# Re-slotted miscellaneous job table, and start-up work for batch 0 redistributed among the DMA queue, the Vector engine and GpSimd

A Trainium2 kernel in raw Bass, reviewed for correctness before it was run.

## The reference

~~~python
import numpy as np
import jax
import jax.numpy as jnp
def _softmax(x, axis=-1):
    return jax.nn.softmax(x, axis=axis)
def _gelu(x):
    return jax.nn.gelu(x, approximate=True)
def _silu(x):
    return jax.nn.silu(x)
def _sigmoid(x):
    return jax.nn.sigmoid(x)
def _layernorm(x, axis=-1, eps=1e-05):
    m = jnp.mean(x, axis=axis, keepdims=True)
    v = jnp.var(x, axis=axis, keepdims=True)
    return (x - m) / jnp.sqrt(v + eps)
def _scatter_add(tgt, idx, src, axis=0):
    return tgt.at[idx].add(src)
def _segment_sum(src, seg, n):
    return jax.ops.segment_sum(src, seg, n)
kernel_name = 'mk_seq_preln_d1_jaxref_r4_cc7249'
def setup_inputs(seed: int=0):
    np.random.seed(seed)
    _w = jnp.asarray
    def _L0_attn_setup():
        import jax, jax.numpy as jnp
        import numpy as np
        NEG = -1000000000.0
        def _attention(x, Wq, bq, Wk, bk, Wv, bv, Wo, num_heads=16):
            B, N, E = x.shape
            H = num_heads
            D = E // H
            scale = D ** (-0.5)
            q = (jnp.einsum('bne,fe->bnf', x, Wq) + bq).reshape(B, N, H, D).transpose(0, 2, 1, 3)
            k = (jnp.einsum('bne,fe->bnf', x, Wk) + bk).reshape(B, N, H, D).transpose(0, 2, 1, 3)
            v = (jnp.einsum('bne,fe->bnf', x, Wv) + bv).reshape(B, N, H, D).transpose(0, 2, 1, 3)
            scores = jnp.einsum('bhqd,bhkd->bhqk', q, k) * scale
            scores = scores.at[:, :, 0, -1].set(NEG)
            scores = scores.at[:, :, -1, 0].set(NEG)
            weights = jax.nn.softmax(scores, axis=-1)
            out = jnp.einsum('bhqk,bhkd->bhqd', weights, v)
            out = out.transpose(0, 2, 1, 3).reshape(B, N, E)
            return jnp.einsum('bne,fe->bnf', out, Wo)
        key = jax.random.key(seed)
        ks = jax.random.split(key, 8)
        B, N, E = (4, 512, 256)
        s = E ** (-0.5)
        return {'x': jax.random.normal(ks[0], (B, N, E), jnp.float32), 'Wq': jax.random.normal(ks[1], (E, E), jnp.float32) * s, 'bq': jax.random.normal(ks[2], (E,), jnp.float32) * 0.02, 'Wk': jax.random.normal(ks[3], (E, E), jnp.float32) * s, 'bk': jax.random.normal(ks[4], (E,), jnp.float32) * 0.02, 'Wv': jax.random.normal(ks[5], (E, E), jnp.float32) * s, 'bv': jax.random.normal(ks[6], (E,), jnp.float32) * 0.02, 'Wo': jax.random.normal(ks[7], (E, E), jnp.float32) * s}
    _L0_attn_in = _L0_attn_setup()
    def _L0_ffn_setup():
        import jax, jax.numpy as jnp
        import numpy as np
        B, T, D, E, FF, K = (4, 256, 256, 8, 512, 2)
        SINKHORN_ITERS = 3
        def _sinkhorn(log_alpha, iters=SINKHORN_ITERS):
            for _ in range(iters):
                log_alpha = log_alpha - jax.nn.logsumexp(log_alpha, axis=-1, keepdims=True)
                log_alpha = log_alpha - jax.nn.logsumexp(log_alpha, axis=-2, keepdims=True)
            gates = jnp.exp(log_alpha)
            return gates / (jnp.sum(gates, axis=-1, keepdims=True) + 1e-08)
        key = jax.random.key(seed)
        ks = jax.random.split(key, 7)
        scale = 0.02
        return {'x': jax.random.normal(ks[0], (B, T, D), dtype=jnp.float32), 'router_w': jax.random.normal(ks[1], (E, D), dtype=jnp.float32) * scale, 'router_b': jnp.zeros((E,), dtype=jnp.float32), 'temperature': jnp.ones((1,), dtype=jnp.float32) * 0.5, 'wg': jax.random.normal(ks[2], (E, D, FF), dtype=jnp.float32) * scale, 'wp': jax.random.normal(ks[3], (E, D, FF), dtype=jnp.float32) * scale, 'wo': jax.random.normal(ks[4], (E, FF, D), dtype=jnp.float32) * scale}
    _L0_ffn_in = _L0_ffn_setup()
    _d = {'L0_attn_x': _L0_attn_in['x'], 'L0_attn_Wq': _L0_attn_in['Wq'], 'L0_attn_bq': _L0_attn_in['bq'], 'L0_attn_Wk': _L0_attn_in['Wk'], 'L0_attn_bk': _L0_attn_in['bk'], 'L0_attn_Wv': _L0_attn_in['Wv'], 'L0_attn_bv': _L0_attn_in['bv'], 'L0_attn_Wo': _L0_attn_in['Wo'], 'L0_ffn_router_w': _L0_ffn_in['router_w'], 'L0_ffn_router_b': _L0_ffn_in['router_b'], 'L0_ffn_temperature': _L0_ffn_in['temperature'], 'L0_ffn_wg': _L0_ffn_in['wg'], 'L0_ffn_wp': _L0_ffn_in['wp'], 'L0_ffn_wo': _L0_ffn_in['wo']}
    _x0 = _d['L0_attn_x']
    _d['L0_attn_x'] = jax.random.normal(jax.random.fold_in(jax.random.key(seed), 1), (16, 512, 256), dtype=_x0.dtype)
    del _x0
    return _d
def reference(L0_attn_x, L0_attn_Wq, L0_attn_bq, L0_attn_Wk, L0_attn_bk, L0_attn_Wv, L0_attn_bv, L0_attn_Wo, L0_ffn_router_w, L0_ffn_router_b, L0_ffn_temperature, L0_ffn_wg, L0_ffn_wp, L0_ffn_wo):
    def _L0_attn_ref(x, Wq, bq, Wk, bk, Wv, bv, Wo):
        import jax, jax.numpy as jnp
        import numpy as np
        NEG = -1000000000.0
        def _attention(x, Wq, bq, Wk, bk, Wv, bv, Wo, num_heads=16):
            B, N, E = x.shape
            H = num_heads
            D = E // H
            scale = D ** (-0.5)
            q = (jnp.einsum('bne,fe->bnf', x, Wq) + bq).reshape(B, N, H, D).transpose(0, 2, 1, 3)
            k = (jnp.einsum('bne,fe->bnf', x, Wk) + bk).reshape(B, N, H, D).transpose(0, 2, 1, 3)
            v = (jnp.einsum('bne,fe->bnf', x, Wv) + bv).reshape(B, N, H, D).transpose(0, 2, 1, 3)
            scores = jnp.einsum('bhqd,bhkd->bhqk', q, k) * scale
            scores = scores.at[:, :, 0, -1].set(NEG)
            scores = scores.at[:, :, -1, 0].set(NEG)
            weights = jax.nn.softmax(scores, axis=-1)
            out = jnp.einsum('bhqk,bhkd->bhqd', weights, v)
            out = out.transpose(0, 2, 1, 3).reshape(B, N, E)
            return jnp.einsum('bne,fe->bnf', out, Wo)
        return _attention(x, Wq, bq, Wk, bk, Wv, bv, Wo, num_heads=16)
    def _L0_ffn_ref(x, router_w, router_b, temperature, wg, wp, wo):
        import jax, jax.numpy as jnp
        import numpy as np
        B, T, D, E, FF, K = (4, 256, 256, 8, 512, 2)
        SINKHORN_ITERS = 3
        def _sinkhorn(log_alpha, iters=SINKHORN_ITERS):
            for _ in range(iters):
                log_alpha = log_alpha - jax.nn.logsumexp(log_alpha, axis=-1, keepdims=True)
                log_alpha = log_alpha - jax.nn.logsumexp(log_alpha, axis=-2, keepdims=True)
            gates = jnp.exp(log_alpha)
            return gates / (jnp.sum(gates, axis=-1, keepdims=True) + 1e-08)
        temp = jnp.maximum(temperature, 0.1)
        scores = (jnp.einsum('btd,ed->bte', x, router_w) + router_b) / temp
        gates = _sinkhorn(scores)
        topk_vals, topk_idx = jax.lax.top_k(gates, K)
        topk_gates = topk_vals / (jnp.sum(topk_vals, axis=-1, keepdims=True) + 1e-08)
        g = jax.nn.relu(jnp.einsum('btd,edf->btef', x, wg))
        p = jnp.einsum('btd,edf->btef', x, wp)
        all_out = jnp.einsum('btef,efd->bted', g * p, wo)
        gathered = jnp.take_along_axis(all_out, topk_idx[..., None], axis=2)
        expert_out = jnp.sum(gathered * topk_gates[..., None], axis=2)
        return x + expert_out
    x = L0_attn_x
    x = x + _L0_attn_ref(_layernorm(x, axis=-1), L0_attn_Wq, L0_attn_bq, L0_attn_Wk, L0_attn_bk, L0_attn_Wv, L0_attn_bv, L0_attn_Wo)
    x = x + _L0_ffn_ref(_layernorm(x, axis=-1), L0_ffn_router_w, L0_ffn_router_b, L0_ffn_temperature, L0_ffn_wg, L0_ffn_wp, L0_ffn_wo)
    return x
_drawn_inputs = setup_inputs
def setup_inputs(seed=0):
    import zlib
    import numpy as np
    out = dict(_drawn_inputs(seed))
    spreads = {'L0_ffn_router_b': (0.0, 0.8)}
    factors = {'L0_attn_bq': 8.0,
     'L0_attn_bk': 8.0,
     'L0_attn_bv': 2.841,
     'L0_ffn_router_w': 5.429,
     'L0_ffn_wg': 5.77,
     'L0_ffn_wp': 4.767,
     'L0_ffn_wo': 4.764}
    for name, (base, spread) in spreads.items():
        noise = np.random.default_rng([zlib.crc32(name.encode()), seed]).standard_normal(out[name].shape)
        drawn = base * np.exp(spread * noise) if base else spread * noise
        out[name] = jnp.asarray(drawn.astype(out[name].dtype))
    for name, factor in factors.items():
        out[name] = (out[name] * factor).astype(out[name].dtype)
    return out
~~~

## The kernel before

This version passed the check below.

Parts that the change does not touch are left out, as marked.

~~~python
from contextlib import ExitStack
import concourse.bass as bass
from concourse import mybir
ALU = mybir.AluOpType
ACT = mybir.ActivationFunctionType
AX_X = mybir.AxisListType.X
F32 = mybir.dt.float32
U32 = mybir.dt.uint32
BF16 = mybir.dt.bfloat16
P = 128
NEG = -1.0e9
LN_EPS = 1e-5
Q_PART = (0, 0, 1, 0, 2, 1)
K_PART = (0, 1, 0, 2, 0, 1)
PAIRS = len(Q_PART)
MISC = [
    ("q_proj", 1, 0, "act", "cur", (0, 1, 3, 4)),
    ("max_rows", 3, 1, "act", "prev", (3,)),
    ("xn_cols", 0, 1, "act", "routed", (6,)),
    ("xn_cols", 1, 0, "act", "routed", (7,)),
    ("router", 0, 1, "dve", "routed", (10, 11)),
    ("k_proj", 1, 0, "act", "cur", (11, 12, 13, 15)),
    ("out_rows", 1, 1, "dve", "prev", (14,)),
    ("v_proj", 0, 0, "dve", "cur", (19, 20, 21, 23)),
    ("col_sums", 0, 1, "act", "routed", (22,)),
    ("max_rows", 0, 1, "act", "cur", (25,)),
    ("out_rows", 2, 1, "dve", "prev", (28,)),
    ("v_proj", 1, 0, "dve", "cur", (29, 31, 32, 33)),
    ("col_sums", 1, 1, "act", "routed", (33,)),
    ("x_cols", 0, 1, "act", "next", (35,)),
    ("x_cols", 1, 0, "act", "next", (37,)),
    ("out_rows", 3, 1, "dve", "prev", (38,)),
    ("max_rows", 1, 1, "act", "cur", (41,)),
    ("q_proj", 0, 0, "act", "next", (40, 41, 42, 43)),
    ("col_sums", 2, 1, "act", "routed", (44,)),
    ("att_cols", 0, 1, "act", "prev", (47,)),
    ("k_proj", 0, 0, "act", "next", (46, 47, 48, 49)),
    ("att_cols", 1, 1, "act", "prev", (50,)),
    ("max_rows", 2, 1, "act", "cur", (53,)),
    ("ranks", 0, 1, "dve", "routed", (55,)),
    ("att_out", 0, 0, "dve", "prev", (54, 55, 56, 57)),
    ("att_out", 1, 1, "dve", "prev", (58, 59, 60, 61)),
    ("out_rows", 0, 0, "dve", "cur", (60,)),
]
def same_batch(arg):
    return arg < 3
def present(b, who):
    return {"cur": b < 16, "prev": 0 < b < 17, "next": b < 15, "routed": b > 1}[who]
def bank_of(name, arg):
    return next(bank for n, a, bank, _, _, _ in MISC if (n, a) == (name, arg))
def jobs_before(b, name, arg):
    n = 0
    for other, a, bank, _, who, _ in MISC:
        if (other, a) == (name, arg):
            return n
        if bank == bank_of(name, arg) and present(b, who):
            n += 1
    raise ValueError(name)
def jobs_in(b, bank):
    return sum(1 for _, _, bk, _, who, _ in MISC if bk == bank and present(b, who))
def filled(b, name, arg):
    bank = bank_of(name, arg)
    if isinstance(b, int):
        return sum(jobs_in(i, bank) for i in range(b)) + jobs_before(b, name, arg) + 1
    ahead = jobs_in(0, bank) + jobs_in(1, bank) - 2 * jobs_in(2, bank)
    return b * jobs_in(2, bank) + (ahead + jobs_before(2, name, arg) + 1)
def build(nc, x, Wq, bq, Wk, bk, Wv, bv, Wo, router_w, router_b, temperature, wg, wp, wo, out, dbg=None):
    B, N, E = x.shape
    H, D = 16, E // 16
    NE, _, FF = wg.shape
    KT = E // P
    TT = N // P
    GROUPS, GH = 4, 4
    STEP = GH * TT
    UNITS = GROUPS * STEP
    QROWS = PAIRS * D
    MASK_ROW = QROWS
    MAX_ROW = QROWS + 2
    SROWS = MAX_ROW + 3
    K_LAST, K_FIRST, MINUS, Q_FIRST, Q_LAST = range(5)
    BATCH_TILES = B * TT
    SCALE = float(D) ** -0.5
    J = BATCH_TILES
    TOP = 2
    REGION = B * N + P
    MIN_TILES = TOP * B * N // P
    NT = (TOP * B * N + NE * (P - 1)) // P
    ROW = E + 2
    ITERS = 3
    IOTAS = 9
    ROUTE_START = 13
    PERIOD = 11
    FT = FF // P
    assert out.shape[0] == B * N + P
    assert (B, TT, KT, H) == (16, 4, 2, 16) and NE * KT == B
    with ExitStack() as ctx:
        def sb(name, shape, dt):
            return ctx.enter_context(nc.sbuf_tensor(name, shape, dt))
        def psum(name, shape, dt):
            return ctx.enter_context(nc.psum_tensor(name, shape, dt))
        def sem(name):
            return ctx.enter_context(nc.semaphore(name))
# ... lines 103 to 190 left out
        slots_d = nc.dram_tensor("slots_scratch", (NE * REGION + (NT - MIN_TILES + 1) * P, ROW), F32, kind="Internal").ap()
        passed = sem("passed")
        w_loaded = sem("w_loaded")
        small_loaded = sem("small_loaded")
        const_set = sem("const_set")
        edge_set = sem("edge_set")
        edges_placed = sem("edges_placed")
        ident_set = sem("ident_set")
        w_turned = sem("w_turned")
        w_copied = sem("w_copied")
        bias_scaled = sem("bias_scaled")
        x_loaded = sem("x_loaded")
        xres_loaded = sem("xres_loaded")
        ln_stats = [sem("ln1_stats"), sem("ln2_stats")]
        ln_mean = [sem("ln1_mean"), sem("ln2_mean")]
        ln_varp = [sem("ln1_varp"), sem("ln2_varp")]
        ln_rstd = [sem("ln1_rstd"), sem("ln2_rstd")]
        ln_done = [sem("ln1_done"), sem("ln2_done")]
        s1_full, s1_read = sem("s1_full"), sem("s1_read")
        s2_full, exp_done = sem("s2_full"), sem("exp_done")
        pv_part = sem("pv_part")
        o_read = sem("o_read")
        rden_set = sem("rden_set")
        job_full = [sem("job_full0"), sem("job_full1")]
        job_read = [sem("job_read0"), sem("job_read1")]
        split_step = sem("split_step")
        parts_set = [sem("parts_set0"), sem("parts_set1")]
        msplit_step = sem("msplit_step")
        mhigh_set = sem("mhigh_set")
        mparts_set = sem("mparts_set")
        stack_placed = [sem(f"stack_placed{g}") for g in range(GROUPS)]
        max_placed = [sem(f"max_placed{g}") for g in range(GROUPS)]
        base_set = sem("base_set")
        base_stored = sem("base_stored")
        tinv_set = sem("tinv_set")
        less_row_max, row_exp_set = sem("less_row_max"), sem("row_exp_set")
        row_sum_set, row_log_set = sem("row_sum_set"), sem("row_log_set")
        part_max_set, col_max_set = sem("part_max_set"), sem("col_max_set")
        col_log_set, col_inv_set = sem("col_log_set"), sem("col_inv_set")
        less_col_max, col_exp_set = sem("less_col_max"), sem("col_exp_set")
        balanced, gates_set = sem("balanced"), sem("gates_set")
        route_const = sem("route_const")
        iota_set = sem("iota_set")
        route_chain = sem("route_chain")
        dve_chain = sem("dve_chain")
        sel_set = sem("sel_set")
        slotf_set = sem("slotf_set")
        table_set = sem("table_set")
        pads_set = sem("pads_set")
        pad_placed = sem("pad_placed")
        beyond_placed = sem("beyond_placed")
# ... lines 242 to 285 left out
        def _(pe):
# ... lines 287 to 290 left out
            for m in range(4):
                for e in range(KT):
                    n = 2 * m + e
                    if n >= 2:
                        pe.wait_ge(w_copied, n - 1)
                    for f in range(2):
                        last = nc.tensor.transpose(s1[:, n % 2, f * P:(f + 1) * P],
                                                   wnat[:, m, f, e * P:(e + 1) * P], ident[:, :])
                    last.then_inc(w_turned, 1)
            pe.wait_ge(small_loaded, 16 * 12)
            pe.wait_ge(w_copied, 7)
            for e in range(KT):
                last = nc.tensor.transpose(s1[:, 0, e * NE:(e + 1) * NE], rw[:, e * P:(e + 1) * P], ident[0:NE, 0:NE])
            last.then_inc(w_turned, 1)
            pe.wait_ge(w_copied, 9)
            def job(b, name, arg, piece, pieces):
                bank = bank_of(name, arg)
# ... lines 308 to 340 left out
                elif name == "att_cols":
                    wait_other(pe, job_read, b, "out_rows", 3, bank)
                    for t in range(TT):
                        last = nc.tensor.transpose(o[:, t * P:(t + 1) * P], att[:, t, arg * P:(arg + 1) * P], ident[:, :])
# ... lines 345 to 429 left out
            for qk in range(2):
                w = (wqT, wkT)[qk]
                pe.wait_ge(w_copied, 11)
                for e in range(KT):
                    last = mm(misc[:, qk, :], w[:, e, 0:P], xc[:, e, :], e == 0, e == KT - 1)
                last.then_inc(w_turned, 1)
            pe.wait_ge(w_copied, 13)
            over_batches(pe, body)
            tile_g, tile_p, tile_hT, tile_y, tile_t = s1[:, 0, :], s1[:, 1, :], s2[:, 0, :], s2[:, 1, 0:E], s1[:, 2, 0:KT * P]
# ... lines 439 to 490 left out
        def _(act):
# ... lines 492 to 494 left out
            for m in range(4):
                for e in range(KT):
# ... lines 497 to 504 left out
                    else:
                        last = copy(dst, src)
                    last.then_inc(w_copied, 1)
            act.wait_ge(w_turned, 9)
            copy(rwT[:, :, :], s1[:, 0, 0:KT * NE].rearrange("p (k n) -> p k n", k=KT)).then_inc(w_copied, 1)
            act.wait_ge(small_loaded, 16 * 12)
            act.mul(bias[:, :, 0], bias[:, :, 0], SCALE).then_inc(bias_scaled, 1)
            act.wait_ge(bias_scaled, 1)
            for e in range(KT):
                act.wait_ge(w_turned, 10 + e)
                copy(xc[:, e, :], s1[:, e, :]).then_inc(w_copied, 1)
            def project_out(qk, m, src, dst):
                scale = SCALE if qk == 0 else 1.0
                return nc.scalar.activation(dst, src, ACT.Identity, bias=bias[:, m, qk:qk + 1], scale=scale)
            for qk in range(2):
                act.wait_ge(w_turned, 12 + qk)
                project_out(qk, 0, misc[:, qk, :], qk32[:, qk, 0, :])
                project_out(qk, 0, misc[:, qk, :], parts[:, 0, qk, 0, :]).then_inc(w_copied, 1)
            def job(b, name, arg):
                bank = bank_of(name, arg)
# ... lines 525 to 531 left out
                elif name in ("q_proj", "k_proj"):
                    qk = 0 if name == "q_proj" else 1
                    n = b if arg else b + 1
                    wait(act, parts_set[arg], 2 * n)
                    project_out(qk, arg, src, qk32[:, qk, arg, :])
                    for g in (2 * arg, 2 * arg + 1):
# ... lines 538 to 564 left out
            def outputs(b, g):
# ... lines 566 to 570 left out
                if is_reg(n) or n > 0:
                    wait(act, job_full[bank_of("out_rows", pg)], filled(it, "out_rows", pg))
                copy(o32[:, :], pv[:, :]).then_inc(o_read, 1)
            def route(n, at):
# ... lines 575 to 623 left out
        def _(dve):
            nc.vector.memset(vau[:, :, :, D:2 * D], 1.0).then_inc(const_set, 1)
            nc.vector.memset(nhalf[:, :], -0.5).then_inc(const_set, 1)
            tt, ts, red = nc.vector.tensor_tensor, nc.vector.tensor_scalar, nc.vector.tensor_reduce
            def along(a):
# ... lines 629 to 631 left out
            def ln_statistics(which, src, b, tiles):
                if 0 in tiles:
                    wait(dve, ln_done[which], b * TT)
                for t in tiles:
                    nc.vector.bn_stats(stats[:, which, t, :], src[:, t, :]).then_inc(ln_stats[which], 1)
            def ln_means(which, b):
                for t in range(TT):
                    wait_apart(dve, ln_stats[which], b * TT + t + 1)
                    nc.vector.bn_aggr(mv[:, which, t, :], stats[:, which, t, :]).then_inc(ln_mean[which], 1)
            def ln_apply(which, dst, src, b, tiles):
                dve.wait_ge(ln_rstd[which], b + 1)
                for t in tiles:
                    nc.vector.tensor_scalar(dst[:, t, :], src[:, t, :], mv[:, which, t, 0:1], rstd[:, which, t:t + 1],
                                            ALU.subtract, ALU.mult).then_inc(ln_done[which], 1)
            def job(b, name, arg):
                bank = bank_of(name, arg)
# ... lines 648 to 656 left out
                elif name == "out_rows":
# ... lines 658 to 660 left out
                    if is_reg(b) or b > 1 or (arg, b) not in ((0, 0),):
                        wait(dve, job_read[bank_of("out_rows", pa)], filled(it, "out_rows", pa))
                    nc.vector.reciprocal(rden[:, :, :], rows[:, :, :, D]).then_inc(rden_set, 1)
                    dve.wait_ge(rden_set, bb * GROUPS + arg + 1)
                    if arg == 0 and (is_reg(bb) or bb > 0):
# ... lines 666 to 686 left out
            ROUTE_LINKS = 31
            def route(n, at):
# ... lines 689 to 701 left out
                if at == PERIOD * ITERS + 1:
# ... lines 703 to 705 left out
                    link(nc.vector.scalar_tensor_tensor(out=col_log[:, :], in0=col_sum[:, 1, :], scalar=-1.0,
                                                        in1=col_log[:, :], op0=ALU.add, op1=ALU.add))
                    tt(sc[:, :, :], sc[:, :, :], per_expert(col_log[:, :]), ALU.subtract).then_inc(balanced, 1)
                if 0 <= it < ITERS:
                    done = n * ITERS + it + 1
                    if at % PERIOD == 0:
                        link(red(row_red[:, :], sc[:, :, :], AX_X, ALU.max))
                        tt(sc[:, :, :], sc[:, :, :], along(row_red[:, :]), ALU.subtract).then_inc(less_row_max, 1)
                    if at % PERIOD == 2:
                        dve.wait_ge(row_exp_set, done)
# ... lines 716 to 721 left out
                    if at % PERIOD == 6:
                        dve.wait_ge(col_max_set, done)
                        tt(sc[:, :, :], sc[:, :, :], per_expert(col_red[:, 1, :]), ALU.subtract).then_inc(less_col_max, 1)
                if at == 18:
                    wait(dve, srow_placed[1], 16 * TT * n)
                    nc.vector.tensor_copy(srow[:, 1, :, 0:E], srow[:, 0, :, 0:E]).then_inc(srow_set, 1)
                if at == 36:
                    dve.wait_ge(gates_set, n + 1)
# ... lines 730 to 745 left out
                if at == 40:
                    tt(chosen[:, 0:TT, :], sel[:, 0, :, :], sel[:, 1, :, :], ALU.add).then_inc(sel_set, 1)
                if at == 41:
                    link(tt(row_red[:, :], topv[:, 0, :], topv[:, 1, :], ALU.add))
# ... lines 750 to 754 left out
                if at == 44:
# ... lines 756 to 758 left out
                    link(red(posf[:, :, :], sel[:, :, :, :], AX_X, ALU.add))
                    nc.vector.tensor_copy(sidx[:, :, :], posf[:, :, :]).then_inc(srow_set, 1)
                    assert routed[0] == ROUTE_LINKS
            def maxima(b, g, s):
# ... lines 763 to 765 left out
                dve.wait_ge(s1_full, n + 1)
                nc.vector.tensor_reduce(mx[:, g % 2, s % TT, s // TT:s // TT + 1], s1[:, s1_bank(g * STEP + s), :], AX_X, ALU.max)\
                    .then_inc(s1_read, 1)
            def body(b):
                for step in range(GROUPS):
                    for s in range(STEP):
                        if here(b, "cur"):
                            maxima(b, step, s)
                        at = (step, s)
                        if here(b, "next"):
                            if at == (0, 5):
                                dve.wait_ge(x_loaded, 16 * (b + 2))
                            if at in ((0, 5), (0, 7)):
                                ln_statistics(0, xin, b + 1, ((0, 1) if s == 5 else (2, 3)))
                            if at == (0, 9):
                                ln_means(0, b + 1)
                            if at in ((1, 2), (1, 5)):
                                ln_apply(0, xin, xin, b + 1, ((0, 1) if s == 2 else (2, 3)))
                        if here(b, "prev"):
                            if at in ((3, 11), (3, 15)):
                                i = (s - 11) // 4
                                wait(dve, job_read[bank_of("att_out", i)], filled(b, "att_out", i))
                                ln_statistics(1, xres, b - 1, (2 * i, 2 * i + 1))
                        if here(b, "routed"):
                            if at == (0, 0):
                                ln_means(1, b - 2)
                            if at == (0, 2):
                                if is_reg(b) or b > 2:
                                    dve.wait_ge(srow_placed[0], 16 * TT * (b - 2))
                                    dve.wait_ge(base_set, b - 2)
                                    wait(dve, job_full[bank_of("xn_cols", 1)], filled(b - 1, "xn_cols", 1))
                                ln_apply(1, xn, xres, b - 2, range(TT))
                        if here(b, "routed"):
                            route(b - 2, STEP * step + s)
                        for name, arg in emptied(b, STEP * step + s, "dve"):
                            job(b, name, arg)
            dve.wait_ge(small_loaded, 16 * 12)
            dve.wait_ge(x_loaded, 16)
            ln_statistics(0, xin, 0, range(TT))
            ln_means(0, 0)
            ln_apply(0, xin, xin, 0, range(TT))
            ts(tinv[:, :], tmp1[:, :], 0.1, None, ALU.max).then_inc(tinv_set, 1)
            dve.wait_ge(tinv_set, 1)
            nc.vector.reciprocal(tinv[:, :], tinv[:, :]).then_inc(tinv_set, 1)
            dve.wait_ge(tinv_set, 2)
            dve.wait_ge(iota_set, IOTAS)
            over_batches(dve, body)
            count = [0]
            def link(ins):
                count[0] += 1
                ins.then_inc(dve_chain, 1)
                dve.wait_ge(dve_chain, count[0])
            wait(dve, job_read[bank_of("ranks", 0)], filled(B + 1, "ranks", 0))
            nc.vector.tensor_copy(padu[:, :], next_slot[0:1, :]).then_inc(pads_set, 1)
            n_e = count1[:, :]
            link(tt(n_e, next_slot[0:1, :], regoff[0:1, :], ALU.subtract))
            link(tt(cmp1, n_e.unsqueeze(2).broadcast_to([1, NE, J]), kk[:, :].unsqueeze(1).broadcast_to([1, NE, J]),
                    ALU.is_gt))
            link(red(tiles[:, 0, :], cmp1, AX_X, ALU.add))
            link(nc.vector.tensor_tensor_scan(tiles[:, 1, :], ones[0:1, 0:NE], tiles[:, 0, :], 0.0, ALU.mult, ALU.add))
            over_e = [1, NT, NE]
            link(tt(cmp2, ti[:, :].unsqueeze(2).broadcast_to(over_e), tiles[:, 1, :].unsqueeze(1).broadcast_to(over_e),
                    ALU.is_ge))
            link(tt(cmp3, cmp2, tiles[:, 0, :].unsqueeze(1).broadcast_to(over_e), ALU.mult))
            link(red(tabf[:, 0, :], cmp2, AX_X, ALU.add))
            link(red(tabf[:, 1, :], cmp3, AX_X, ALU.add))
            link(tt(tabf[:, 1, :], ti[:, :], tabf[:, 1, :], ALU.subtract))
            link(ts(tabf[:, 1, :], tabf[:, 1, :], float(P), None, ALU.mult))
            link(ts(tabf[:, 2, :], tabf[:, 0, :], float(REGION), None, ALU.mult))
            link(tt(tabf[:, 1, :], tabf[:, 1, :], tabf[:, 2, :], ALU.add))
            link(ts(tabf[:, 0, :], tabf[:, 0, :], float(NE - 1), None, ALU.min))
            link(nc.vector.tensor_copy(tabu[:, 1, :], tabf[:, 0, :]))
            nc.vector.tensor_copy(tabu[:, 0, :], tabf[:, 1, :]).then_inc(table_set, 1)
            def turn_out(i):
                dve.wait_ge(tinT_full, i + 1)
                nc.vector.tensor_copy(meta[:, 0, :], tin[:, E:E + 2]).then_inc(meta_taken, 1)
                nc.vector.tensor_copy(tinT[:, :, :], s1[:, 2, 0:KT * P].rearrange("p (k n) -> p k n", k=KT))\
                    .then_inc(tinT_read, 1)
            def tile(i, first=False, last=False):
                if not last:
                    dve.wait_ge(p_full, i + 1)
                    dve.wait_ge(g_read, i + 1)
                    wait(dve, hT_full, i)
                    tt(hsb[:, :], gsb[:, :], s1[:, 1, :], ALU.mult).then_inc(h_set, 1)
                    if is_reg(i) or i < NT - 1:
                        turn_out(i + 1)
                if not first:
                    dve.wait_ge(y_full, i)
                    wait(dve, y_added, 16 * (i - 1))
                    nc.vector.tensor_copy(yidx[:, :], meta[:, 2, 0:1]).then_inc(y_read_meta, 1)
                    ts(ysb[:, :], s2[:, 1, 0:E], meta[:, 2, 1:2], None, ALU.mult).then_inc(y_read, 1)
                    dve.wait_ge(y_read, i)
                if not last:
                    nc.vector.tensor_copy(meta[:, 2, :], meta[:, 1, :]).then_inc(meta_step, 1)
                    dve.wait_ge(meta_step, 2 * i + 2)
                    if is_reg(i) or i < NT - 1:
                        dve.wait_ge(meta_taken, i + 2)
                        nc.vector.tensor_copy(meta[:, 1, :], meta[:, 0, :]).then_inc(meta_step, 1)
                        dve.wait_ge(meta_step, 2 * i + 3)
            turn_out(0)
            dve.wait_ge(meta_taken, 1)
            nc.vector.tensor_copy(meta[:, 1, :], meta[:, 0, :]).then_inc(meta_step, 1)
            dve.wait_ge(meta_step, 1)
            tile(0, first=True)
# ... lines 870 to 875 left out
        def _(pool):
            nc.gpsimd.memset(ident[:, :], 0.0).then_inc(ident_set, 1)
            pool.wait_ge(ident_set, 1)
            nc.gpsimd.affine_select(out=ident[:, :], in_=ident[:, :], compare_op=ALU.not_equal, fill=1.0, base=0,
                                    pattern=[[-1, P]], channel_multiplier=1).then_inc(ident_set, 1)
            pool.wait_ge(ident_set, 2)
            nc.gpsimd.tensor_copy(identb[:, :], ident[:, :]).then_inc(ident_set, 1)
            nc.gpsimd.memset(edge[:, :, :], 0.0).then_inc(edge_set, 1)
            pool.wait_ge(edge_set, 1)
            nc.gpsimd.memset(edge[:, K_LAST, N - 1:N], 1.0).then_inc(edge_set, 1)
            nc.gpsimd.memset(edge[:, K_FIRST, 0:1], 1.0).then_inc(edge_set, 1)
# ... lines 887 to 889 left out
            def rsqrt(which, b):
                wait_apart(pool, ln_mean[which], TT * (b + 1))
                nc.gpsimd.tensor_scalar(varp[:, which, :], mv[:, which, :, 1], LN_EPS, None, ALU.add)\
                    .then_inc(ln_varp[which], 1)
                wait_apart(pool, ln_varp[which], b + 1)
                nc.gpsimd.tensor_tensor(rstd[:, which, :], varp[:, which, :], nhalf[:, :], ALU.pow)\
                    .then_inc(ln_rstd[which], 1)
            def split_rest(value, hi, mid, lo, left, step_sem, done, n):
                nc.gpsimd.tensor_tensor(left, value, hi, ALU.subtract).then_inc(step_sem, 1)
                wait_apart(pool, step_sem, 2 * n + 1)
                nc.gpsimd.tensor_copy(mid, left).then_inc(step_sem, 1)
                wait_apart(pool, step_sem, 2 * n + 2)
                nc.gpsimd.tensor_tensor(lo, left, mid, ALU.subtract).then_inc(done, 1)
            def split_qk(b, m, qk):
                n = 4 * b + 2 * m + qk
                if is_reg(n) or n > 0:
                    if qk == 1:
                        wait_apart(pool, parts_set[m], 2 * b + 1)
                    elif m == 1:
                        wait_apart(pool, parts_set[0], 2 * b + 2)
                    else:
                        wait_apart(pool, parts_set[1], 2 * b)
                hi, mid, lo = (parts[:, m, qk, i, :] for i in range(3))
                split_rest(qk32[:, qk, m, :], hi, mid, lo, rest[:, :], split_step, parts_set[m], n)
            def split_max(b, g):
                n = GROUPS * b + g
                value = mx[:, g % 2, :, :]
                hi, mid, lo = (mxparts[:, g % 2, :, i, :] for i in range(3))
                if is_reg(n) or n > 1:
                    pg, it = {0: (2, b - 1), 1: (3, b), 2: (0, b), 3: (1, b)}[g]
                    wait_apart(pool, job_full[bank_of("max_rows", pg)], filled(it, "max_rows", pg))
                wait_apart(pool, mparts_set, n)
                wait_apart(pool, s1_read, b * UNITS + STEP * (g + 1))
                nc.gpsimd.tensor_copy(hi, value).then_inc(mhigh_set, 1)
                wait_apart(pool, mhigh_set, n + 1)
                split_rest(value, hi, mid, lo, mxleft[:, :, :], msplit_step, mparts_set, n)
            pool.wait_ge(const_set, 2)
            rsqrt(0, 0)
            for qk in range(2):
                pool.wait_ge(w_copied, 12 + qk)
                split_qk(0, 0, qk)
            def scatter(n, c):
                if c == 0 or not is_reg(n):
                    wait_apart(pool, srow_set, 4 * (n + 1))
                for t in range(TT):
                    nc.gpsimd.indirect_dma_start(slots_d, bass.IndirectOffsetOnAxis(ap=sidx[:, c, t:t + 1], axis=0),
                                                 srow[:, c, t, :], None).then_inc(srow_placed[c], 16)
            def body(b):
                for at in range(GROUPS * STEP):
                    if at == 0 and here(b, "prev"):
                        split_max(b - 1, 3)
                    if at == 1 and here(b, "routed"):
                        rsqrt(1, b - 2)
                    if at == 4 and here(b, "routed"):
                        wait_apart(pool, ln_done[1], TT * (b - 1))
                        nc.gpsimd.tensor_tensor(xres[:, :, :], xres[:, :, :], xn[:, :, :], ALU.add).then_inc(base_set, 1)
                    if at in (6, 19) and here(b, "cur"):
                        qk, name = ((0, "q_proj"), (1, "k_proj"))[(at - 6) // 13]
                        wait_apart(pool, job_read[bank_of(name, 1)], filled(b, name, 1))
                        split_qk(b, 1, qk)
                    if at == 13 and here(b, "next"):
                        rsqrt(0, b + 1)
                    if at in (18, 29, 40) and here(b, "routed"):
                        it = (at - ROUTE_START) // PERIOD
                        wait_apart(pool, part_max_set, (b - 2) * ITERS + it + 1)
                        nc.gpsimd.partition_all_reduce(col_red[:, 1, :], col_red[:, 0, :], P, bass.bass_isa.ReduceOp.max)\
                            .then_inc(col_max_set, 1)
                    if at in (22, 33, 49) and here(b, "cur"):
                        split_max(b, at // STEP - 1)
                    if at in (46, 51) and here(b, "next"):
                        qk, name = ((0, "q_proj"), (1, "k_proj"))[(at - 46) // 5]
                        wait_apart(pool, job_read[bank_of(name, 0)], filled(b, name, 0))
                        split_qk(b + 1, 0, qk)
                    if at == 57 and here(b, "routed"):
                        scatter(b - 2, 0)
# ... lines 965 to 967 left out
            nc.gpsimd.memset(padrow[:, :], 0.0).then_inc(route_const, 1)
            pool.wait_ge(route_const, 2)
            nc.gpsimd.affine_select(out=lower[:, :], in_=ones[:, :], compare_op=ALU.is_gt, fill=0.0, base=0,
                                    pattern=[[1, P]], channel_multiplier=-1).then_inc(route_const, 1)
            nc.gpsimd.memset(chosen[:, :, :], 0.0).then_inc(route_const, 1)
            for o, pattern, base, mult in (
                    (srow[:, 0, :, E], [[P, TT]], -N, 1), (srow[:, 1, :, E], [[P, TT]], -N, 1),
                    (next_slot[:, :], [[REGION, NE]], 0, 0), (rev[:, :], [[-1, NE]], NE, 0),
                    (regoff[:, :], [[REGION, NE]], 0, 0), (pidx[:, :], [[1, 1]], 0, 1),
                    (kk[:, :], [[P, J]], 0, 0), (ti[:, :], [[1, NT]], 0, 0),
                    (padrow[:, E:E + 1], [[1, 1]], B * N, 1)):
                nc.gpsimd.iota(o, pattern=pattern, base=base, channel_multiplier=mult,
                                  allow_small_or_imprecise_dtypes=True).then_inc(iota_set, 1)
            over_batches(pool, body)
            scatter(B - 1, 1)
            def add(i):
                wait_apart(pool, y_read, i + 1)
                wait_apart(pool, y_read_meta, i + 1)
                wait_apart(pool, y_added, 16 * i)
                nc.gpsimd.indirect_dma_start(out, bass.IndirectOffsetOnAxis(ap=yidx[:, :], axis=0), ysb[:, :], None,
                                             compute_op=ALU.add).then_inc(y_added, 16)
            pool.wait_ge(base_stored, 16 * (B + 1))
            add(0)
            with pool.Fori(1, NT) as i:
                add(i)
            pool.wait_ge(y_added, 16 * NT)
        @block.sync
        def _(sp):
            def rows(t, b):
                return t[bass.ds(b * N, N), :].rearrange("(t p) e -> p t e", p=P)
            x_flat = x.rearrange("b n e -> (b n) e")
            for m, w in enumerate((Wq, Wk, Wv, Wo)):
                sp.dma_start(wnat[:, m, :, :], w.rearrange("(f p) e -> p f e", p=P)).then_inc(w_loaded, 16)
            sp.dma_start(xin[:, :, :], rows(x_flat, 0)).then_inc(x_loaded, 16)
            for qk, bb in enumerate((bq, bk)):
                for q in range(4):
                    src = bb[q * 64:(q + 1) * 64].rearrange("(h d o) -> d h o", h=GH, o=1)
                    with nc.allow_non_contiguous_dma("64 single biases"):
                        sp.dma_start(bias[64 * (q % 2):64 * (q % 2) + 64, q // 2, qk:qk + 1], src)\
                            .then_inc(small_loaded, 16)
            sp.dma_start(rw[:, :], router_w).then_inc(small_loaded, 16)
            with nc.allow_non_contiguous_dma("rows for all partitions"):
                sp.dma_start(bvb[:, :], bv.unsqueeze(0).broadcast_to([P, E])).then_inc(small_loaded, 16)
                sp.dma_start(rbb[:, :], router_b.unsqueeze(0).broadcast_to([P, NE])).then_inc(small_loaded, 16)
                sp.dma_start(tmp1[:, :], temperature.unsqueeze(0).broadcast_to([P, 1])).then_inc(small_loaded, 16)
            sp.wait_ge(edge_set, 6)
            for dst, row, src in ((kst, MASK_ROW, K_LAST), (kst, MASK_ROW + 1, K_FIRST), (kst, MAX_ROW, MINUS),
                                  (kst, MAX_ROW + 1, MINUS), (kst, MAX_ROW + 2, MINUS),
                                  (qst, MASK_ROW, Q_FIRST), (qst, MASK_ROW + 1, Q_LAST)):
                sp.dma_start(dst[row:row + 1, :, :], edge[:, src, :].unsqueeze(1).broadcast_to([1, H, N]))\
                    .then_inc(edges_placed, 16)
            def place_stack(b, g, which=(0, 1)):
                m, half = g // 2, g % 2
                wait_apart(sp, s2_full, (b - 1) * UNITS + (g + 1) * STEP)
                for qk in which:
                    dst, pick = ((qst, Q_PART), (kst, K_PART))[qk]
                    wait_apart(sp, parts_set[m], 2 * b + 1 + qk)
                    for c in range(PAIRS):
                        sp.dma_start(dst[c * D:(c + 1) * D, GH * g:GH * (g + 1), :],
                                     parts[64 * half:64 * half + 64, m, qk, pick[c], :]).then_inc(stack_placed[g], 16)
            def place_max(b, g):
                it = b + 1 if g == 3 else b
                wait_apart(sp, job_read[bank_of("max_rows", g)], filled(it, "max_rows", g))
                for i in range(3):
                    sp.dma_start(qst[MAX_ROW + i:MAX_ROW + i + 1, GH * g:GH * (g + 1), :],
                                 mrows[GH * i:GH * (i + 1), :]).then_inc(max_placed[g], 16)
            def body(b):
                if here(b, "next"):
                    if is_reg(b) or b > 0:
                        wait_apart(sp, job_full[bank_of("x_cols", 1)], filled(b - 1, "x_cols", 1))
                    else:
                        sp.wait_ge(w_turned, 11)
                    sp.dma_start(xin[:, :, :], rows(x_flat, b + 1)).then_inc(x_loaded, 16)
                if here(b, "cur"):
                    place_stack(b, 1)
                if here(b, "prev"):
                    place_max(b - 1, 3)
                if here(b, "routed"):
                    wait_apart(sp, base_set, b - 1)
                    sp.dma_start(rows(out, b - 2), xres[:, :, :]).then_inc(base_stored, 16)
                if here(b, "cur"):
                    place_stack(b, 2)
                    place_max(b, 0)
                if here(b, "prev"):
                    wait_apart(sp, base_stored, 16 * b)
                    sp.dma_start(xres[:, :, :], rows(x_flat, b - 1)).then_inc(xres_loaded, 16)
                if here(b, "cur"):
                    place_stack(b, 3)
# ... lines 1056 to 1094 left out
_INS = ["x", "Wq", "bq", "Wk", "bk", "Wv", "bv", "Wo"]
_FFN = ["router_w", "router_b", "temperature", "wg", "wp", "wo"]
def kernel(**inputs):
# ... lines 1098 to 1103 left out
    for name in ["L0_attn_" + n for n in _INS] + ["L0_ffn_" + n for n in _FFN]:
        a = _np.ascontiguousarray(inputs[name])
        arrays[f"in_{name}"] = a
        args.append(nc.dram_tensor(f"in_{name}", a.shape, _mybir.dt.from_np(a.dtype), kind="ExternalInput").ap())
    shape = inputs["L0_attn_x"].shape
    tokens = shape[0] * shape[1]
    args.append(nc.dram_tensor("out_0", (tokens + P, shape[2]), _mybir.dt.float32, kind="ExternalOutput").ap())
# ... lines 1111 to 1114 left out
~~~

## The change

The change shortens the start of the kernel and smooths the steady-state schedule. The first load of `x` goes ahead of the weight loads. The hi/mid/lo split of the first K projection moves from GpSimd to the Vector engine, so that the Q and K splits of batch 0 run side by side. Several entries of `MISC` move by a few slots, and the list is re-sorted so that each job is filled when its operands are ready.

~~~diff
--- before.py
+++ after.py
@@ -13,35 +13,35 @@
 Q_PART = (0, 0, 1, 0, 2, 1)
 K_PART = (0, 1, 0, 2, 0, 1)
 PAIRS = len(Q_PART)
 MISC = [
+    ("max_rows", 3, 1, "act", "prev", (3,)),
     ("q_proj", 1, 0, "act", "cur", (0, 1, 3, 4)),
-    ("max_rows", 3, 1, "act", "prev", (3,)),
     ("xn_cols", 0, 1, "act", "routed", (6,)),
     ("xn_cols", 1, 0, "act", "routed", (7,)),
     ("router", 0, 1, "dve", "routed", (10, 11)),
-    ("k_proj", 1, 0, "act", "cur", (11, 12, 13, 15)),
-    ("out_rows", 1, 1, "dve", "prev", (14,)),
-    ("v_proj", 0, 0, "dve", "cur", (19, 20, 21, 23)),
+    ("out_rows", 1, 1, "dve", "prev", (15,)),
+    ("k_proj", 1, 0, "act", "cur", (12, 13, 15, 16)),
     ("col_sums", 0, 1, "act", "routed", (22,)),
+    ("v_proj", 0, 0, "dve", "cur", (20, 21, 23, 24)),
     ("max_rows", 0, 1, "act", "cur", (25,)),
     ("out_rows", 2, 1, "dve", "prev", (28,)),
     ("v_proj", 1, 0, "dve", "cur", (29, 31, 32, 33)),
     ("col_sums", 1, 1, "act", "routed", (33,)),
     ("x_cols", 0, 1, "act", "next", (35,)),
     ("x_cols", 1, 0, "act", "next", (37,)),
-    ("out_rows", 3, 1, "dve", "prev", (38,)),
-    ("max_rows", 1, 1, "act", "cur", (41,)),
+    ("max_rows", 1, 1, "act", "cur", (38,)),
+    ("out_rows", 3, 1, "dve", "prev", (41,)),
     ("q_proj", 0, 0, "act", "next", (40, 41, 42, 43)),
     ("col_sums", 2, 1, "act", "routed", (44,)),
     ("att_cols", 0, 1, "act", "prev", (47,)),
     ("k_proj", 0, 0, "act", "next", (46, 47, 48, 49)),
     ("att_cols", 1, 1, "act", "prev", (50,)),
     ("max_rows", 2, 1, "act", "cur", (53,)),
     ("ranks", 0, 1, "dve", "routed", (55,)),
     ("att_out", 0, 0, "dve", "prev", (54, 55, 56, 57)),
+    ("out_rows", 0, 0, "dve", "cur", (60,)),
     ("att_out", 1, 1, "dve", "prev", (58, 59, 60, 61)),
-    ("out_rows", 0, 0, "dve", "cur", (60,)),
 ]
 def same_batch(arg):
     return arg < 3
 def present(b, who):
@@ -213,8 +213,9 @@
         rden_set = sem("rden_set")
         job_full = [sem("job_full0"), sem("job_full1")]
         job_read = [sem("job_read0"), sem("job_read1")]
         split_step = sem("split_step")
+        k_left_set = sem("k_left_set")
         parts_set = [sem("parts_set0"), sem("parts_set1")]
         msplit_step = sem("msplit_step")
         mhigh_set = sem("mhigh_set")
         mparts_set = sem("mparts_set")
@@ -798,13 +799,20 @@
                         if here(b, "routed"):
                             route(b - 2, STEP * step + s)
                         for name, arg in emptied(b, STEP * step + s, "dve"):
                             job(b, name, arg)
-            dve.wait_ge(small_loaded, 16 * 12)
             dve.wait_ge(x_loaded, 16)
             ln_statistics(0, xin, 0, range(TT))
             ln_means(0, 0)
             ln_apply(0, xin, xin, 0, range(TT))
+            dve.wait_ge(w_copied, 13)
+            left = att[:, 0:2, :].rearrange("p t e -> p (t e)")
+            tt(left, qk32[:, 1, 0, :], parts[:, 0, 1, 0, :], ALU.subtract).then_inc(k_left_set, 1)
+            dve.wait_ge(k_left_set, 1)
+            nc.vector.tensor_copy(parts[:, 0, 1, 1, :], left).then_inc(k_left_set, 1)
+            dve.wait_ge(k_left_set, 2)
+            tt(parts[:, 0, 1, 2, :], left, parts[:, 0, 1, 1, :], ALU.subtract).then_inc(parts_set[0], 1)
+            dve.wait_ge(small_loaded, 16 * 12)
             ts(tinv[:, :], tmp1[:, :], 0.1, None, ALU.max).then_inc(tinv_set, 1)
             dve.wait_ge(tinv_set, 1)
             nc.vector.reciprocal(tinv[:, :], tinv[:, :]).then_inc(tinv_set, 1)
             dve.wait_ge(tinv_set, 2)
@@ -924,11 +932,11 @@
                 wait_apart(pool, mhigh_set, n + 1)
                 split_rest(value, hi, mid, lo, mxleft[:, :, :], msplit_step, mparts_set, n)
             pool.wait_ge(const_set, 2)
             rsqrt(0, 0)
-            for qk in range(2):
-                pool.wait_ge(w_copied, 12 + qk)
-                split_qk(0, 0, qk)
+            pool.wait_ge(w_copied, 12)
+            split_qk(0, 0, 0)
+            pool.sem_inc(split_step, 2)
             def scatter(n, c):
                 if c == 0 or not is_reg(n):
                     wait_apart(pool, srow_set, 4 * (n + 1))
                 for t in range(TT):
@@ -995,11 +1003,11 @@
         def _(sp):
             def rows(t, b):
                 return t[bass.ds(b * N, N), :].rearrange("(t p) e -> p t e", p=P)
             x_flat = x.rearrange("b n e -> (b n) e")
+            sp.dma_start(xin[:, :, :], rows(x_flat, 0)).then_inc(x_loaded, 16)
             for m, w in enumerate((Wq, Wk, Wv, Wo)):
                 sp.dma_start(wnat[:, m, :, :], w.rearrange("(f p) e -> p f e", p=P)).then_inc(w_loaded, 16)
-            sp.dma_start(xin[:, :, :], rows(x_flat, 0)).then_inc(x_loaded, 16)
             for qk, bb in enumerate((bq, bk)):
                 for q in range(4):
                     src = bb[q * 64:(q + 1) * 64].rearrange("(h d o) -> d h o", h=GH, o=1)
                     with nc.allow_non_contiguous_dma("64 single biases"):
~~~

## The check

The check is the build for the chip, then a run in the instruction-level simulator with its race detector on. The run must end, and the outputs must be finite and agree with the reference within bounds. The ways it can end:

A. it passes
B. a data race: two accesses to the same memory (SBUF, PSUM or DRAM) that nothing orders, a PSUM bank conflict among them
C. a semaphore race: a wait that different increments can meet, or an increment or clear that is not ordered with a wait and can change what the wait sees
D. deadlock or hang: instructions wait on each other for ever, whether the build finds the cycle, the simulator stops, or the run times out
E. NaN or inf turns up in an output or on the way
F. wrong values: finite, but they differ from the reference by more than the check allows
G. a read of memory that was never written or still holds another tile's data, or an access out of bounds
H. the build refuses the kernel: no space, an operand or instruction that the hardware rules do not allow, or a check of the builder such as low-precision accumulation
I. the chip stops the program with an error

## The review, before the run

**Producers of `parts_set[0]` (least trusted).** Before, GpSimd ran `split_qk(0, 0, 0)` and then `split_qk(0, 0, 1)`. Count 1 therefore meant "Q parts ready" and count 2 meant "K parts ready".

Now GpSimd does only Q, and the Vector engine ends K with `tt(parts[:, 0, 1, 2, :], ...).then_inc(parts_set[0], 1)`. GpSimd starts at `w_copied >= 12` and the Vector engine at `w_copied >= 13`. Neither waits for the other to finish. The Architecture page of the Trainium skill says engines run in parallel and synchronise only through semaphores, so the two increments can land in either order.

Who waits on the count:
- `place_stack(b, g)` waits `parts_set[m] >= 2 * b + 1 + qk`. For b=0, m=0, qk=0 this is `>= 1`, and six DMAs then read `parts[..., 0, 0, pick[c], :]`. K's increment alone satisfies this wait. SP would then read the Q mid and lo parts while GpSimd still writes them.
- With qk=1 it waits `>= 2`, which needs both increments and is safe.
- `split_qk(0, 1, 0)` waits `2 * b + 2 = 2`, which is safe.
- ACT's `wait(act, parts_set[arg], 2 * n)` with n=1 is 2, also safe.

Timing does not settle it. GpSimd starts one projection pair earlier, but the skill's GPSIMD page puts its two-input elementwise work at about half the Vector engine's rate. The finishes may be close.

The SP prologue is not shown. The group-0 stack of batch 0 must be placed before the loop, and the natural call is `place_stack(0, 0)` with `which=(0, 1)`, whose first wait is `>= 1`. A prologue that waits for 2 first would close this.

**`split_step`.** The Q split leaves 2, and its own waits on 1 and 2 have passed. `pool.sem_inc(split_step, 2)` makes 4. The next split is n=2 and waits for 5 and 6. Safe.

**`k_left_set`.** The Vector engine increments it twice and waits for 1 and 2. It fences both reads of `left`. Safe.

**Scratch in `att`.** `att[:, 0:2, :]` is 2×256 = 512 columns, matching `qk32[:, 1, 0, :]`. The first other writer is `out_rows` 0 at slot 60 of batch 0, on the same engine. It comes long after the stack DMA that waits for count 2. Safe.

**Reads of `qk32` and the hi part.** `dve.wait_ge(w_copied, 13)` follows ACT's 8+1+2+2 increments, so the K projection is complete. Safe.

**Deadlock at start.** The Vector engine reaches the wait for 13 only after `ln_apply`, which supplies PE's transposes of `xin`. ACT's path to 13 needs `small_loaded`, PE and the layer norm, and nothing visible that the Vector engine does later. GpSimd's iotas do not depend on the K split. The delayed `small_loaded` wait still precedes `tinv`. Safe.

**Load order.** `x` and the weights use separate buffers and semaphores. Safe.

**`MISC`, bank 0.** The order is unchanged: q1, xn1, k1, v0, v1, x1, q0, k0, att_out0, out_rows0. Slots ascend (0–4, 7, 12–16, 20–24, 29–33, 37, 40–43, 46–49, 54–57, 60). Safe.

**`MISC`, bank 1.** Only `max_rows` 1 (now 38) and `out_rows` 3 (now 41) swap. `filled` derives every count from the list, so fills and reads move together.
- `split_max(b, 1)` is issued at GpSimd slot 33, before 38.
- `out_rows` 3 at 41 precedes `att_cols` 0 at 47 in the same bank, including b=1, where `col_sums` is absent.
- `out_rows` 0 and `att_out` 1 share slot 60 but use different banks.

No cycle or PSUM conflict found.

**Numerics and build.** The hi/mid/lo subtraction is the same arithmetic as before, with the same fp32 and bf16 operands. One more semaphore is needed. No shape or dtype problem seen.

The open fault is the wait for 1, which two unordered engines can meet. A detector that checks semaphores names it directly. One that follows only the actual increment would report the data race, or nothing if GpSimd finishes first.

Chances: A 25%, B 16%, C 50%, D 3%, E 1%, F 2%, G 1%, H 1%, I 1%.

Forecast: C

## The result

The version failed with a semaphore race.

~~~text
SemaphoreRace: DVE (I-4912) increments semaphore 135:parts_set0 from 1 to 2 and is not ordered after SP (I-7666)'s wait for it >= 1, which can be met by Pool (I-6891) (incremented it to 1) and also by this update: on hardware the wait may pass after either.
~~~

## The repair

A later version passed the same check. Against the failing version:

~~~diff
--- before.py
+++ after.py
@@ -208,19 +208,19 @@
         ln_done = [sem("ln1_done"), sem("ln2_done")]
         s1_full, s1_read = sem("s1_full"), sem("s1_read")
         s2_full, exp_done = sem("s2_full"), sem("exp_done")
         pv_part = sem("pv_part")
         o_read = sem("o_read")
         rden_set = sem("rden_set")
         job_full = [sem("job_full0"), sem("job_full1")]
         job_read = [sem("job_read0"), sem("job_read1")]
         split_step = sem("split_step")
-        k_left_set = sem("k_left_set")
+        q_split = sem("q_split")
         parts_set = [sem("parts_set0"), sem("parts_set1")]
         msplit_step = sem("msplit_step")
         mhigh_set = sem("mhigh_set")
         mparts_set = sem("mparts_set")
         stack_placed = [sem(f"stack_placed{g}") for g in range(GROUPS)]
         max_placed = [sem(f"max_placed{g}") for g in range(GROUPS)]
         base_set = sem("base_set")
         base_stored = sem("base_stored")
         tinv_set = sem("tinv_set")
@@ -798,25 +798,26 @@
                                 ln_apply(1, xn, xres, b - 2, range(TT))
                         if here(b, "routed"):
                             route(b - 2, STEP * step + s)
                         for name, arg in emptied(b, STEP * step + s, "dve"):
                             job(b, name, arg)
             dve.wait_ge(x_loaded, 16)
             ln_statistics(0, xin, 0, range(TT))
             ln_means(0, 0)
             ln_apply(0, xin, xin, 0, range(TT))
-            dve.wait_ge(w_copied, 13)
+            dve.wait_ge(w_copied, 12)
             left = att[:, 0:2, :].rearrange("p t e -> p (t e)")
-            tt(left, qk32[:, 1, 0, :], parts[:, 0, 1, 0, :], ALU.subtract).then_inc(k_left_set, 1)
-            dve.wait_ge(k_left_set, 1)
-            nc.vector.tensor_copy(parts[:, 0, 1, 1, :], left).then_inc(k_left_set, 1)
-            dve.wait_ge(k_left_set, 2)
-            tt(parts[:, 0, 1, 2, :], left, parts[:, 0, 1, 1, :], ALU.subtract).then_inc(parts_set[0], 1)
+            hi, mid, lo = (parts[:, 0, 0, i, :] for i in range(3))
+            tt(left, qk32[:, 0, 0, :], hi, ALU.subtract).then_inc(q_split, 1)
+            dve.wait_ge(q_split, 1)
+            nc.vector.tensor_copy(mid, left).then_inc(q_split, 1)
+            dve.wait_ge(q_split, 2)
+            tt(lo, left, mid, ALU.subtract).then_inc(q_split, 1)
             dve.wait_ge(small_loaded, 16 * 12)
             ts(tinv[:, :], tmp1[:, :], 0.1, None, ALU.max).then_inc(tinv_set, 1)
             dve.wait_ge(tinv_set, 1)
             nc.vector.reciprocal(tinv[:, :], tinv[:, :]).then_inc(tinv_set, 1)
             dve.wait_ge(tinv_set, 2)
             dve.wait_ge(iota_set, IOTAS)
             over_batches(dve, body)
             count = [0]
             def link(ins):
@@ -927,21 +928,23 @@
                     pg, it = {0: (2, b - 1), 1: (3, b), 2: (0, b), 3: (1, b)}[g]
                     wait_apart(pool, job_full[bank_of("max_rows", pg)], filled(it, "max_rows", pg))
                 wait_apart(pool, mparts_set, n)
                 wait_apart(pool, s1_read, b * UNITS + STEP * (g + 1))
                 nc.gpsimd.tensor_copy(hi, value).then_inc(mhigh_set, 1)
                 wait_apart(pool, mhigh_set, n + 1)
                 split_rest(value, hi, mid, lo, mxleft[:, :, :], msplit_step, mparts_set, n)
             pool.wait_ge(const_set, 2)
             rsqrt(0, 0)
-            pool.wait_ge(w_copied, 12)
-            split_qk(0, 0, 0)
+            pool.wait_ge(w_copied, 13)
+            pool.wait_ge(q_split, 3)
             pool.sem_inc(split_step, 2)
+            pool.sem_inc(parts_set[0], 1)
+            split_qk(0, 0, 1)
             def scatter(n, c):
                 if c == 0 or not is_reg(n):
                     wait_apart(pool, srow_set, 4 * (n + 1))
                 for t in range(TT):
                     nc.gpsimd.indirect_dma_start(slots_d, bass.IndirectOffsetOnAxis(ap=sidx[:, c, t:t + 1], axis=0),
                                                  srow[:, c, t, :], None).then_inc(srow_placed[c], 16)
             def body(b):
                 for at in range(GROUPS * STEP):
                     if at == 0 and here(b, "prev"):
~~~

## Which parts matter

Each of these was run through the same check:

- the repair without its part at lines 936 to 939 (from `pool.wait_ge(w_copied, 12)`) of the failing version: failed with a data race ("RaceCondition: Single-core race (core 0) / WRITE(parts) without proper synchronization with prior op READ(parts) which is DVE instruction #17, but this WRITE is only synchronized with DVE instructions through #14. / Prior Instruction I-4912 : DVE TensorTensor wait:S[q_split]>=2 out=[dt.bfloat16@parts_set+1024:[[6144, 128], [1, 512]]] in=[dt.float32@att_set:[[1024, 128], [1, 512]], dt.bfloat16@parts_set+512:[[6144, 128], [1, 512]]] op=AluOpType.subtract  update:S[q_split]++1")

## Why

**The fault.** In the version before, GpSimd alone raised `parts_set[0]` for batch 0. `split_qk(0, 0, 0)` took it to 1. `split_qk(0, 0, 1)` took it to 2, after its own `wait_apart(pool, parts_set[m], 2 * b + 1)`. Count 1 therefore meant that the Q parts were ready, and count 2 that the K parts were ready too.

The change leaves the Q split on GpSimd and moves the K split to the Vector engine. That split ends in `tt(parts[:, 0, 1, 2, :], left, parts[:, 0, 1, 1, :], ALU.subtract).then_inc(parts_set[0], 1)`. GpSimd starts after `pool.wait_ge(w_copied, 12)` and the Vector engine after `dve.wait_ge(w_copied, 13)`. No printed line makes either wait for the other's last instruction. Either increment can be the first, so count 1 no longer names a tensor.

The wait that depends on that meaning is in `place_stack`: `wait_apart(sp, parts_set[m], 2 * b + 1 + qk)`. With b=0, m=0 and qk=0 it asks for 1. In the simulated run Pool came first ("incremented it to 1") and the Vector engine raised the count "from 1 to 2". The tool objects because that second increment "is not ordered after" SP's wait and could have met it instead.

If the K increment lands first, SP issues the six Q copies. `Q_PART = (0, 0, 1, 0, 2, 1)`, so three of them read part 0, which ACT wrote before `w_copied` reached 12. The other three read parts 1 and 2, which GpSimd may still be writing.

**What the repair does.** The two splits change engines. The Vector engine splits Q and counts on a new semaphore, ending with `tt(lo, left, mid, ALU.subtract).then_inc(q_split, 1)`. GpSimd runs `pool.wait_ge(q_split, 3)`, then `pool.sem_inc(parts_set[0], 1)`, then `split_qk(0, 0, 1)`.

GpSimd is again the only engine that raises `parts_set[0]` at start-up. The first increment follows the last Q write. The second comes from a K split that itself waits for count 1. Only the Q increment can meet SP's wait for 1, so this cures the fault and does more than quiet the check.

**The part run.** Without the GpSimd lines, the Vector engine's Q split stood beside GpSimd's old `split_qk(0, 0, 0)`. The check then reported a data race on `parts`. The printed Vector instruction reads offset 512 and writes offset 1024. With rows of 512 elements these are the mid and lo parts of Q. The message does not name the conflicting writer, but the code points to GpSimd's copy into the same mid part. The GpSimd lines are thus needed with the Vector lines. The Vector half left out alone is not run.

**What has nothing to do with it.** The reordered `MISC` rows, the earlier load of `x` and the later `small_loaded` wait all stay in the version that passed. `pool.sem_inc(split_step, 2)` also stays: it stands in for the split done on the other engine, and K then waits for 3 and 4. The Vector wait dropping from 13 to 12 follows from splitting Q instead of K. `k_left_set` becoming `q_split` is a rename, but the third count on it carries the handoff.

A smaller repair would leave K on the Vector engine, end it with an increment of `k_left_set`, and have GpSimd, after its Q split, wait for both `parts_set[0] >= 1` and `k_left_set >= 3` before raising `parts_set[0]` again (not run). The wait for 1 is needed because a bare `pool.sem_inc` is a sequencer operation, which does not wait for the Q split's last instruction to complete.

**Not settled.** The message does not say which `place_stack` call SP's I-7666 belongs to, and SP's prologue is left out. No run shows the increments in the other order.

## On a chip

It could do harm: if the Vector engine finished K first, three of SP's six copies could put unfinished Q mid and lo parts into `qst`, giving wrong scores for batch 0 with nothing to stop the program. This rests on the code, on the tool's "on hardware the wait may pass after either", and on the Architecture page of the Trainium skill, which says engines run in parallel and synchronise only through semaphores. How often that order would occur is not shown.

## The review in hindsight

The review named the fault and chose the right letter. The deciding step was to ask what each count of `parts_set[0]` meant before the change, find that it now had two producers with no order between them, and carry `2 * b + 1 + qk` to 1 for b=0, qk=0: "K's increment alone satisfies this wait." It also refused to let the likely timing stand in for an order. That mattered, because in the simulated run GpSimd did come first and the check still failed.

The message confirms the three parties: Pool and DVE as the incrementers, and SP as the waiter for 1. The review's guess that the wait sits in a prologue call `place_stack(0, 0)` is neither confirmed nor refuted.

One detail could be sharper. The review says that six DMAs read `parts[..., 0, 0, pick[c], :]` and that SP would read the mid and lo parts too early, without saying how many of the six are exposed. By `Q_PART` three of the six read those parts; the others read the high part, which is ready by then.

## What to carry to other kernels

When work moves from one engine to another, list every semaphore it increments and ask whether some wait relies on the order of those increments. When the increments are not ordered, a count below the total need not say which producer is done. Look for one engine that raises the semaphore, with the other handing over through its own semaphore as this repair does, or for a wait that orders the two increments. Even on one engine, check that an increment issued by the sequencer waits for any engine instruction whose increment has to come first. A run in which the expected engine happens to come first proves nothing: here it did, and the check still failed.
